# A change to a kernel

A Trainium2 kernel in raw Bass. Each change is traced through the code before it is run; then its result is given, and at the end why.

## The inputs

From the reference program:

~~~python
kernel_name = 'mk_dlrm_tower_d1_rec_r8_782db6'
~~~

The reference program's inputs, by name, type and shape:

~~~text
dense_ctx: float32 [2048, 16]
ids: int32 [2048, 32]
tbl_0: float32 [125000, 64]
tbl_1: float32 [1000, 64]
tbl_2: float32 [1000, 64]
tbl_3: float32 [1250, 64]
tbl_4: float32 [12500, 64]
tbl_5: float32 [1000, 64]
tbl_6: float32 [1250, 64]
tbl_7: float32 [12500, 64]
tbl_8: float32 [1250, 64]
tbl_9: float32 [1000, 64]
tbl_10: float32 [12500, 64]
tbl_11: float32 [1250, 64]
tbl_12: float32 [125000, 64]
tbl_13: float32 [125000, 64]
tbl_14: float32 [12500, 64]
tbl_15: float32 [12500, 64]
tbl_16: float32 [1000, 64]
tbl_17: float32 [12500, 64]
tbl_18: float32 [1000, 64]
tbl_19: float32 [1250, 64]
tbl_20: float32 [1000, 64]
tbl_21: float32 [12500, 64]
tbl_22: float32 [12500, 64]
tbl_23: float32 [1250, 64]
tbl_24: float32 [1000, 64]
tbl_25: float32 [1250, 64]
tbl_26: float32 [1000, 64]
tbl_27: float32 [1000, 64]
tbl_28: float32 [1000, 64]
tbl_29: float32 [1250, 64]
tbl_30: float32 [1000, 64]
tbl_31: float32 [1250, 64]
W_top1: float32 [544, 512]
b_top1: float32 [512]
W_top2: float32 [512, 256]
b_top2: float32 [256]
W_top3: float32 [256, 1]
L0_rec_kernels: float32 [496, 64, 64]
~~~

## The kernel

This version passes the check below.

~~~python
from contextlib import ExitStack
import concourse.bass as bass
from concourse import mybir
B, F, D = 2048, 32, 64
DENSE, H1, H2 = 16, 512, 256
P = 128
NQ = 8
QB = B // NQ
TILES = QB // P
STAGES = F // 2
GATHERS = 2 * TILES
GR = STAGES
HR = 8
XR = 2 * STAGES
IN_FLIGHT = 4
PR = 8
BA = 4
BD = 1
MR = 3
COLS = 4
YC = 4
YN = QB // YC
def pair_index(i, j):
    return i * F - i * (i + 1) // 2 + j - i - 1
TURNED = [(1, _m) for _m in range(4)] + [(2, _m) for _m in range(4)] + [(3, _m) for _m in range(8)]
NT = len(TURNED) * TILES
BY_VECTOR = [_i in (1, 5, 7, 11, 13, 16, 18, 20, 22, 25, 28, 31) for _i in range(NT)]
RANK = [sum(v == BY_VECTOR[_i] for v in BY_VECTOR[:_i]) for _i in range(NT)]
NTD = sum(BY_VECTOR)
NTA = NT - NTD
EVEN = []
_rest = []
for _a in range(STAGES):
    for _m in range(_a):
        if (_a // COLS, _m) not in TURNED:
            _rest.append((_a, _a, _m, _m))
        if len(_rest) == 2:
            EVEN.append(sorted(_rest, key=lambda e: e[2]))
            _rest = []
    if _a % COLS == COLS - 1:
        EVEN.append([(_b - 1, _b, _b - 1, _b) for _b in (_a - 2, _a)])
NE = len(EVEN)
GROUP = 4
NG = NE // GROUP
NS = NE + NT
FIRST = [min(s for s, e in enumerate(EVEN) if any(a in d for d in e)) for a in range(STAGES)]
TURNED_FIRST = [2, 2, 4, 4, 8, 10, 10, 12, 12, 13, 15, 15, 17, 17, 19, 20, 20, 21, 22, 23, 23, 24, 24, 25, 26, 26,
                26, 27, 28, 29, 29, 30]
TURNED_LATER = [0, 1, 3, 4, 6, 7, 8, 8, 9, 10, 11, 11, 12, 13, 17, 17, 18, 19, 19, 20, 20, 21, 21, 22, 22, 23, 23,
                24, 24, 26, 27, 30]
def order_of(turned_after):
    steps = []
    for e in range(NE):
        steps.append(("even", e))
        steps += [("turned", i) for i, at in enumerate(turned_after) if at == e]
    return steps
STEPS = [order_of(TURNED_FIRST)] + [order_of(TURNED_LATER)] * (NQ - 1)
STEP_OF = [{e: s for s, e in enumerate(steps)} for steps in STEPS]
K_AT = {}
_n = 0
for _what, _i in STEPS[0]:
    if _what == "even":
        K_AT[_what, _i] = _n
        _n += 2
    elif _i % TILES == 0:
        K_AT[_what, _i // TILES] = _n
        _n += COLS
NK = _n
LAST_TURNED = [{c: max(at["turned", i] for i in range(NT) if TURNED[i // TILES][0] == c) for c, _ in TURNED} for at in STEP_OF]
QUADS_OF_BLOCK = 16
GROUPS_OF_BLOCK = QUADS_OF_BLOCK // GROUP
NB = NG // GROUPS_OF_BLOCK
TURNED_OF_BLOCK = P // (4 * COLS)
ZB = len(TURNED) // TURNED_OF_BLOCK
ZTURNED, ZSHORT = NB, NB + ZB
NZ = NB + ZB + 1
SUM_ROWS = F
ZLAST = SUM_ROWS + DENSE
K_LOADS = [4, 4, 8] + [16] * 7
K_OF = [n for n, size in enumerate(K_LOADS) for _ in range(size)]
STAGES_AT_ONCE = [1] + [2] * (NQ - 1)
AHEAD, BEHIND = {}, {}
PLACED = (
    ("x", 0, BEHIND, -9, 1),
    ("x", 2, AHEAD, -2, -2),
    ("x", 4, BEHIND, -1, -1),
    ("x", 6, BEHIND, 3, -1),
    ("x", 8, BEHIND, 7, -1),
    ("x", 10, BEHIND, 11, 1),
    ("x", 12, BEHIND, 15, -2),
    ("x", 14, AHEAD, 18, -1),
    ("xsum", 0, AHEAD, 9, -2),
    ("t", 0, AHEAD, 6, -1),
    ("h1", 0, AHEAD, 10, 0),
    ("h1", 1, AHEAD, 13, -2),
    ("h1", 2, BEHIND, 19, 2),
    ("h1", 3, AHEAD, 21, 1),
    ("h2", 0, AHEAD, 22, 3),
    ("h2", 1, AHEAD, 25, 0),
    ("y", 0, BEHIND, 27, 1),
)
FIRST_AHEAD = (0, 0, 0, 1, 1, 1, 2, 5, 6, 8, 11, 12, 17, 19, 22, 25)
KEEP_Z_LATER = 4
KEPT_LATER = {(_what, _n): _later for _what, _n, _, _, _later in PLACED}
for _a in range(STAGES):
    AHEAD.setdefault((0, FIRST_AHEAD[_a]), []).append(("x", 0, _a))
for _q in range(1, NQ + 1):
    for _what, _n, _where, _e, _ in PLACED:
        if _what == "x":
            if _q < NQ:
                _where.setdefault(divmod(NE * _q + _e, NE), []).append(("x", _q, _n))
        elif NE * _q + _e < NE * NQ:
            _where.setdefault(divmod(NE * _q + _e, NE), []).append((_what, _q - 1, _n))
ORDER = [e for q in range(NQ) for s in range(NE) for e in AHEAD.get((q, s), []) + BEHIND.get((q, s), [])]
TAIL = [e for e in [("xsum", NQ - 1, 0)] if e not in ORDER] + [("t", NQ - 1, _b) for _b in range(ZB)]
ORDER += TAIL
PLACE = {e: n for n, e in enumerate(ORDER)}
SUM_BEHIND = (2, 4)
PIECE = 4 * COLS // len(SUM_BEHIND)
OF_SCALAR = [(_q, _n) for _q in range(NQ) for _kind, _n in STEPS[_q] if _kind == "turned" and not BY_VECTOR[_n]]
def sums_due(step):
    due = []
    for piece in reversed(range(len(SUM_BEHIND))):
        q, at = divmod(step - SUM_BEHIND[piece], NS)
        if 0 <= q < NQ and STEPS[q][at][0] == "turned" and not BY_VECTOR[STEPS[q][at][1]]:
            due.append((q, STEPS[q][at][1], piece))
    return due
SUMMED = {}
for _n, (_q, _i, _) in enumerate(e for _s in range(NQ * NS + max(SUM_BEHIND)) for e in sums_due(_s)):
    SUMMED[_q, _i] = _n + 1
KEEPS = {}
for _q in range(NQ):
    for _s, (_kind, _n) in enumerate(STEPS[_q]):
        if _kind == "even":
            _at = _q * NS + _s
            for _e in AHEAD.get((_q, _n), ()):
                KEEPS.setdefault(_at + (_q and KEPT_LATER.get((_e[0], _e[2]), 0) if _e[:2] != ("x", 0) else 0), []).append((0, _e))
            _g = _q * NG + _n // GROUP
            if _n % GROUP == GROUP - 1 and _g and _g % GROUPS_OF_BLOCK == 0:
                KEEPS.setdefault(_at + KEEP_Z_LATER, []).append((1, ("z",) + divmod(_g // GROUPS_OF_BLOCK - 1, NB)))
            for _e in BEHIND.get((_q, _n), ()):
                KEEPS.setdefault(_at + KEPT_LATER[_e[0], _e[2]], []).append((2, _e))
if ("xsum", NQ - 1, 0) in TAIL:
    KEEPS.setdefault(NQ * NS, []).append((3, ("xsum", NQ - 1, 0)))
KEEPS.setdefault(NQ * NS, []).append((3, ("z", NQ - 1, NB - 1)))
for _b in range(ZB):
    KEEPS.setdefault(NQ * NS + (1 if _b < ZB - 1 else max(SUM_BEHIND)), []).append((3, ("t", NQ - 1, _b)))
KEEPS = {_s: [e for _, e in sorted(_l, key=lambda k: k[0])] for _s, _l in KEEPS.items()}
VECTOR_SUMS_BEHIND = (7, 10, 11, 12, 13, 15, 17, 18, 19, 23, 24, 25, 26, 27, 28, 29, 30, 31)
def dlrm_tower(nc, ids, tables, kmat, dense_t, w1, b1, w2, b2, w3, out):
    fp32, i32 = mybir.dt.float32, mybir.dt.int32
    ALU = mybir.AluOpType
    ACT = mybir.ActivationFunctionType
    AX = mybir.AxisListType
    ctx = ExitStack()
    with ctx:
        def sb(name, shape, dt=fp32):
            return ctx.enter_context(nc.sbuf_tensor(name, shape, dt))
        def pb(name, shape, dt=fp32):
            return ctx.enter_context(nc.psum_tensor(name, shape, dt))
        def sem(name):
            return ctx.enter_context(nc.semaphore(name))
        k_sb = sb("k_sb", [P, NK, P])
        x_t = sb("x_t", [P, XR, QB])
        gathered = sb("gathered", [P, TILES, GR, 2 * D])
        x_half = sb("x_half", [P, HR, TILES, 2, D // 2])
        prod = sb("prod", [P, PR, 2, 2 * QB])
        turned_act = sb("turned_act", [P, BA, 2, COLS * P])
        turned_dve = sb("turned_dve", [P, BD, 2, COLS * P])
        z_turned = sb("z_turned", [P, 2, TILES, ZB * P])
        z_sb = sb("z_sb", [P, 2, NZ, QB])
        z_nat = sb("z_nat", [P, 2, TILES, SUM_ROWS])
        w1_sb = sb("w1_sb", [P, NZ, H1])
        w2_sb = sb("w2_sb", [P, H1 // P, H2])
        h1_sb = sb("h1_sb", [P, H1 // P, QB])
        h2_sb = sb("h2_sb", [P, H2 // P, QB])
        y_sb = sb("y_sb", [P, YN])
        idx = sb("idx", [P, NQ * STAGES * GATHERS], i32)
        ident = sb("ident", [P, P])
        sel = sb("sel", [P, 62])
        b1_sb = sb("b1_sb", [P, H1 // P])
        b2_sb = sb("b2_sb", [P, H2 // P])
        w3_sb = sb("w3_sb", [P, H2 // P])
        m_ps = pb("m_ps", [P, MR, 2, 512])
        acc = pb("acc", [P, 512])
        tr = pb("tr", [P, 2, 256])
        zeroed = sem("zeroed")
        consts_ready = sem("consts_ready")
        sel_zeroed = sem("sel_zeroed")
        z_zeroed = sem("z_zeroed")
        idx_loaded = sem("idx_loaded")
        k_loaded = [sem(f"k_loaded{n}") for n in range(len(K_LOADS))]
        small_loaded = sem("small_loaded")
        weights_loaded = sem("weights_loaded")
        dense_loaded = [sem(f"dense_loaded{r}") for r in range(2)]
        gather_landed = [sem(f"gather_landed{r}") for r in range(IN_FLIGHT)]
        tr_filled = sem("tr_filled")
        tr_kept = sem("tr_kept")
        step_done = sem("step_done")
        prod_ready = sem("prod_ready")
        reduced = sem("reduced")
        x_halved = sem("x_halved")
        x_summed = sem("x_summed")
        summed_act = sem("summed_act")
        summed_dve = sem("summed_dve")
        z_kept = sem("z_kept")
        h1_summed = sem("h1_summed")
        h1_ready = sem("h1_ready")
        h2_summed = sem("h2_summed")
        h2_ready = sem("h2_ready")
        y_summed = sem("y_summed")
        y_ready = sem("y_ready")
        y_stored = sem("y_stored")
        LAST = NQ - 1
        FIRST_K = STAGES * GATHERS
        def place(what, q, n):
            return PLACE[what, q, n] + 1
        def place_of_stage(q, a):
            return place("x", q, a - a % STAGES_AT_ONCE[q])
        def slot(q, a):
            return (q * STAGES + a) % XR
        block = ctx.enter_context(nc.Block())
        @block.gpsimd
        def _(pool):
            nc.gpsimd.memset(ident[:], 0.0).then_inc(zeroed, 1)
            pool.wait_ge(zeroed, 1)
            nc.gpsimd.affine_select(out=ident[:], in_=ident[:], compare_op=ALU.not_equal, fill=1.0,
                                    base=0, pattern=[[-1, P]], channel_multiplier=1).then_inc(consts_ready, 1)
            pool.wait_ge(idx_loaded, 16)
            def halve(k):
                G, n = divmod(k, GATHERS)
                t, f = divmod(n, 2)
                pool.wait_ge(gather_landed[k % IN_FLIGHT], (k // IN_FLIGHT + 1) * 16)
                if k < FIRST_K:
                    return
                if n == 0 and G - HR >= STAGES:
                    pool.wait_ge(x_summed, G - HR + 1)
                at = gathered[:, t, G % GR, f * D:(f + 1) * D]
                nc.gpsimd.tensor_tensor(x_half[:, G % HR, t, f, :], at[:, 0:D // 2], at[:, D // 2:D], ALU.add).then_inc(x_halved, 1)
            for k in range(NQ * STAGES * GATHERS):
                G, n = divmod(k, GATHERS)
                q, a = divmod(G, STAGES)
                t, f = divmod(n, 2)
                if k >= IN_FLIGHT:
                    halve(k - IN_FLIGHT)
                if n == 0 and G >= GR:
                    pool.wait_ge(tr_filled, place_of_stage(q - 1, a))
                    if q == 1:
                        pool.wait_ge(x_summed, G - GR + 1)
                    else:
                        pool.wait_ge(x_halved, (G - GR + 1) * GATHERS - FIRST_K)
                    if a // COLS in LAST_TURNED[q - 1]:
                        pool.wait_ge(prod_ready, (q - 1) * NS + LAST_TURNED[q - 1][a // COLS] + 1)
                nc.gpsimd.indirect_dma_start(
                    out=gathered[:, t, G % GR, f * D:(f + 1) * D], out_offset=None, in_=tables[2 * (STAGES - 1 - a) + f],
                    in_offset=bass.IndirectOffsetOnAxis(ap=idx[:, k:k + 1], axis=0),
                ).then_inc(gather_landed[k % IN_FLIGHT], 16)
            for k in range(NQ * STAGES * GATHERS - IN_FLIGHT, NQ * STAGES * GATHERS):
                halve(k)
        @block.sync
        def _(sp):
            sp.dma_start(idx[:], ids).then_inc(idx_loaded, 16)
            sp.dma_start(b1_sb[:], b1).then_inc(small_loaded, 16)
            sp.dma_start(b2_sb[:], b2).then_inc(small_loaded, 16)
            sp.dma_start(w3_sb[:], w3).then_inc(small_loaded, 16)
            at = 0
            for n, size in enumerate(K_LOADS):
                if n > 2:
                    sp.wait_ge(tr_kept, 3 * (n - 2) // 2)
                sp.dma_start(k_sb[:, at:at + size, :], kmat[:, at * P:(at + size) * P].rearrange("p (d n) -> p d n", n=P)).then_inc(k_loaded[n], 16)
                at += size
            sp.dma_start(w1_sb[:], w1.rearrange("(k p) n -> p k n", p=P)).then_inc(weights_loaded, 16)
            sp.dma_start(w2_sb[:], w2.rearrange("(k p) n -> p k n", p=P)).then_inc(weights_loaded, 16)
            sp.wait_ge(z_zeroed, 1)
            for q in range(NQ):
                if q >= 2:
                    sp.wait_ge(tr_kept, place("h1", q - 2, H1 // P - 1))
                sp.dma_start(z_sb[SUM_ROWS:ZLAST, q % 2, ZSHORT, :], dense_t[:, q * QB:(q + 1) * QB]).then_inc(dense_loaded[q % 2], 16)
                if q:
                    sp.wait_ge(tr_kept, place("y", q - 1, 0))
                    sp.dma_start(out[:, (q - 1) * QB:q * QB].rearrange("o (g n) -> (o g) n", n=YN), y_sb[0:P:32, :]).then_inc(y_stored, 16)
            sp.wait_ge(y_ready, 1)
            sp.dma_start(out[:, LAST * QB:NQ * QB].rearrange("o (g n) -> (o g) n", n=YN), y_sb[0:P:32, :]).then_inc(y_stored, 16)
            sp.wait_ge(y_stored, 16 * NQ)
        @block.scalar
        def _(act):
            def keep_x(q, a):
                act.wait_ge(tr_filled, place("x", q, a))
                n = STAGES_AT_ONCE[q]
                if q >= 2:
                    act.wait_ge(prod_ready, (q - 1) * NS)
                nc.scalar.activation(x_t[:, slot(q, a):slot(q, a) + n, :], tr[:, 0:n, :], ACT.Copy).then_inc(tr_kept, 1)
            def keep_h1(q, n):
                act.wait_ge(tr_filled, place("h1", q, n))
                nc.scalar.activation(h1_sb[:, n, :], tr[:, 0, :], ACT.Relu, bias=b1_sb[:, n:n + 1]).then_inc(tr_kept, 1)
            def keep_h2(q, n):
                act.wait_ge(tr_filled, place("h2", q, n))
                nc.scalar.activation(h2_sb[:, n, :], tr[:, 0, :], ACT.Relu, bias=b2_sb[:, n:n + 1]).then_inc(tr_kept, 1)
            def keep_y(q):
                act.wait_ge(tr_filled, place("y", q, 0))
                if q:
                    act.wait_ge(y_stored, 16 * q)
                nc.scalar.activation(y_sb[:], tr[:, 0, 0:YN], ACT.Copy).then_inc(tr_kept, 1)
            def keep_sums_of_x(q):
                act.wait_ge(tr_filled, place("xsum", q, 0))
                nc.scalar.activation(z_sb[0:SUM_ROWS, q % 2, ZSHORT, :], tr[0:SUM_ROWS, 0, :], ACT.Copy).then_inc(tr_kept, 1)
            def keep_turned(q):
                act.wait_ge(tr_filled, place("t", q, 0))
                nc.scalar.activation(z_sb[:, q % 2, ZTURNED:ZTURNED + ZB, :], tr[:, 0:ZB, :], ACT.Copy).then_inc(tr_kept, 1)
            def keep_block_of_turned(q, b):
                act.wait_ge(tr_filled, place("t", q, b))
                nc.scalar.activation(z_sb[:, q % 2, ZTURNED + b, :], tr[:, b, :], ACT.Copy).then_inc(tr_kept, 1)
            def keep_z(q, b):
                act.wait_ge(reduced, (q * NE + QUADS_OF_BLOCK * (b + 1)) // 2)
                nc.scalar.activation(z_sb[:, q % 2, b, :], acc[:, 0:QB], ACT.Copy).then_inc(z_kept, 1)
            def keep(what, q, n):
                if what == "x":
                    keep_x(q, n)
                elif what == "xsum":
                    keep_sums_of_x(q)
                elif what == "z":
                    keep_z(q, n)
                elif what == "t" and q == LAST:
                    keep_block_of_turned(q, n)
                elif what == "t":
                    keep_turned(q)
                elif what == "h1":
                    keep_h1(q, n)
                elif what == "h2":
                    keep_h2(q, n)
                else:
                    keep_y(q)
            def sum_turned(q, i, piece):
                c, t = divmod(i, TILES)
                act.wait_ge(prod_ready, q * NS + STEP_OF[q]["turned", i] + 1)
                for n in range(PIECE * piece, PIECE * (piece + 1)):
                    f, u = divmod(n, 2 * COLS)
                    row = turned_act[:, (q * NTA + RANK[i]) % BA, f, u * D:(u + 1) * D]
                    last = nc.scalar.activation(row, row, ACT.Copy,
                                                accum_out=z_turned[:, q % 2, t, 16 * c + n:16 * c + n + 1])
                last.then_inc(summed_act, 1)
            act.wait_ge(small_loaded, 48)
            for step in range(max(KEEPS) + 1):
                for what in KEEPS.get(step, ()):
                    keep(*what)
                for what in sums_due(step):
                    sum_turned(*what)
            for n in range(H1 // P):
                act.wait_ge(h1_summed, n + 1)
                nc.scalar.activation(h1_sb[:, n, :], m_ps[:, n // 2, n % 2, 0:QB], ACT.Relu,
                                     bias=b1_sb[:, n:n + 1]).then_inc(h1_ready, 1)
            for n in range(H2 // P):
                act.wait_ge(h2_summed, n + 1)
                nc.scalar.activation(h2_sb[:, n, :], m_ps[:, 2, n, 0:QB], ACT.Relu,
                                     bias=b2_sb[:, n:n + 1]).then_inc(h2_ready, 1)
            act.wait_ge(y_summed, 1)
            act.wait_ge(y_stored, 16 * LAST)
            nc.scalar.activation(y_sb[:], tr[:, 0, 0:YN], ACT.Copy).then_inc(y_ready, 1)
        @block.vector
        def _(dve):
            nc.vector.memset(sel[:], 0.0).then_inc(sel_zeroed, 1)
            dve.wait_ge(sel_zeroed, 1)
            nc.vector.memset(sel[0:D, 30:31], 1.0).then_inc(consts_ready, 1)
            nc.vector.memset(sel[D:P, 31:32], 1.0).then_inc(consts_ready, 1)
            nc.vector.memset(z_sb[:, :, ZSHORT, :], 0.0).then_inc(z_zeroed, 1)
            def sum_x(q, a, n):
                G = q * STAGES + a
                if q == 0:
                    for landed in gather_landed:
                        dve.wait_ge(landed, (G + n) * GATHERS // IN_FLIGHT * 16)
                    nc.vector.tensor_reduce(z_nat[:, 0, :, 2 * a:2 * a + 2],
                                            gathered[:, :, G % GR, :].rearrange("p t (f n) -> p t f n", n=D),
                                            axis=AX.X, op=ALU.add).then_inc(x_summed, 1)
                    return
                dve.wait_ge(x_halved, (G + n - STAGES) * GATHERS)
                if q >= 2 and a == 0:
                    dve.wait_ge(tr_filled, place("xsum", q - 2, 0))
                at = G % HR
                nc.vector.tensor_reduce(z_nat[:, q % 2, :, 2 * a:2 * a + 2 * n].rearrange("p t (s f) -> p s t f", f=2),
                                        x_half[:, at:at + n, :, :, :], axis=AX.X, op=ALU.add).then_inc(x_summed, n)
            def product(q, e):
                p, r, (one, two) = q * NS + STEP_OF[q]["even", e], q * NE + e, EVEN[e]
                dve.wait_ge(step_done, p + 1)
                if r >= PR:
                    dve.wait_ge(reduced, (r - PR) // 2 + 1)
                m, n = slot(q, one[2]), slot(q, two[2])
                if one[2] != one[3]:
                    other = x_t[:, m:m + 4, :].rearrange("p (e u) n -> p u e n", u=2)
                elif m == n:
                    other = x_t[:, m, :].unsqueeze(1).unsqueeze(1).to_broadcast([P, 2, 2, QB])
                else:
                    other = x_t[:, m:n + 1:n - m, :].unsqueeze(1).to_broadcast([P, 2, 2, QB])
                nc.vector.tensor_tensor(prod[:, r % PR, :, :].rearrange("p u (e n) -> p u e n", e=2),
                                        m_ps[:, p % MR, :, :].rearrange("p u (e n) -> p u e n", e=2),
                                        other, ALU.mult).then_inc(prod_ready, 1)
            def turned_product(q, i):
                c, t = divmod(i, TILES)
                p, first = q * NS + STEP_OF[q]["turned", i], COLS * TURNED[c][0]
                if t == 0 and q == 0:
                    for landed in gather_landed:
                        dve.wait_ge(landed, (first + COLS) * GATHERS // IN_FLIGHT * 16)
                elif t == 0:
                    dve.wait_ge(x_halved, (q * STAGES + first + COLS) * GATHERS - FIRST_K)
                dve.wait_ge(step_done, p + 1)
                if BY_VECTOR[i]:
                    r = q * NTD + RANK[i]
                    to = turned_dve[:, r % BD, :, :]
                    if r >= BD:
                        dve.wait_ge(summed_dve, r - BD + 1)
                else:
                    r = q * NTA + RANK[i]
                    to = turned_act[:, r % BA, :, :]
                    if r >= BA:
                        dve.wait_ge(summed_act, SUMMED[OF_SCALAR[r - BA]])
                at = (q * STAGES + first) % GR
                other = gathered[:, t, at:at + COLS, :].rearrange("p c n -> p (c n)").unsqueeze(1).to_broadcast([P, 2, COLS * P])
                nc.vector.tensor_tensor(to, m_ps[:, p % MR, :, :], other, ALU.mult).then_inc(prod_ready, 1)
            def sum_turned(q, i):
                c, t = divmod(i, TILES)
                dve.wait_ge(prod_ready, q * NS + STEP_OF[q]["turned", i] + 1)
                if q >= 2:
                    dve.wait_ge(tr_filled, place("t", q - 2, 0))
                nc.vector.tensor_reduce(z_turned[:, q % 2, t, 16 * c:16 * c + 16],
                                        turned_dve[:, (q * NTD + RANK[i]) % BD, :, :].rearrange("p f (u n) -> p f u n", n=D),
                                        axis=AX.X, op=ALU.add).then_inc(summed_dve, 1)
            waiting = []
            for q in range(NQ):
                for s, (kind, n) in enumerate(STEPS[q]):
                    if kind == "turned":
                        if BY_VECTOR[n] and len(waiting) == BD:
                            sum_turned(*waiting.pop(0))
                        turned_product(q, n)
                        if BY_VECTOR[n]:
                            waiting.append((q, n))
                        continue
                    for what, h, a in AHEAD.get((q, n), ()):
                        if what == "x":
                            sum_x(h, a, STAGES_AT_ONCE[h])
                    product(q, n)
                    if waiting and n in VECTOR_SUMS_BEHIND:
                        sum_turned(*waiting.pop(0))
                    for what, h, a in BEHIND.get((q, n), ()):
                        if what == "x":
                            sum_x(h, a, STAGES_AT_ONCE[h])
            for one in waiting:
                sum_turned(*one)
        @block.tensor
        def _(pe):
            pe.wait_ge(consts_ready, 3)
            def free_tr(what, q, n):
                if PLACE[what, q, n]:
                    pe.wait_ge(tr_kept, PLACE[what, q, n])
            def transpose(q, a):
                G, n = q * STAGES + a, STAGES_AT_ONCE[q]
                if q == 0:
                    for landed in gather_landed:
                        pe.wait_ge(landed, (G + n) * GATHERS // IN_FLIGHT * 16)
                else:
                    pe.wait_ge(x_halved, (G + n) * GATHERS - FIRST_K)
                free_tr("x", q, a)
                for c in range(n):
                    for t in range(TILES):
                        last = nc.tensor.transpose(tr[:, c, t * P:(t + 1) * P], gathered[:, t, (G + c) % GR, :], ident[:])
                last.then_inc(tr_filled, 1)
            def sums_of_x(q):
                pe.wait_ge(x_summed, (q + 1) * STAGES)
                for t in range(TILES):
                    last = nc.tensor.transpose(tr[0:SUM_ROWS, 0, t * P:(t + 1) * P], z_nat[:, q % 2, t, :], ident[:])
                last.then_inc(tr_filled, 1)
            def sums_of_turned(q):
                pe.wait_ge(summed_act, max(SUMMED[q, i] for i in range(NT) if not BY_VECTOR[i]))
                pe.wait_ge(summed_dve, (q + 1) * NTD)
                for b in range(ZB):
                    for t in range(TILES):
                        last = nc.tensor.transpose(tr[:, b, t * P:(t + 1) * P], z_turned[:, q % 2, t, b * P:(b + 1) * P], ident[:])
                last.then_inc(tr_filled, 1)
            def layer1(q, n, to, blocks, begin, end):
                for b in blocks:
                    last = nc.tensor.matmul(to, w1_sb[:, b, n * P:(n + 1) * P], z_sb[:, q % 2, b, :],
                                            start=(begin and b == blocks[0]), stop=(end and b == blocks[-1]))
                return last
            def sums_of_block(q, b):
                last_of_block = TURNED_OF_BLOCK * (b + 1) * TILES
                pe.wait_ge(summed_act, max(SUMMED[q, i] for i in range(last_of_block) if not BY_VECTOR[i]))
                pe.wait_ge(summed_dve, q * NTD + sum(BY_VECTOR[:last_of_block]))
                for t in range(TILES):
                    last = nc.tensor.transpose(tr[:, b, t * P:(t + 1) * P], z_turned[:, q % 2, t, b * P:(b + 1) * P], ident[:])
                last.then_inc(tr_filled, 1)
            def layer2(n, to, chunks=range(H1 // P)):
                for c in chunks:
                    last = nc.tensor.matmul(to, w2_sb[:, c, n * P:(n + 1) * P], h1_sb[:, c, :],
                                            start=(c == 0), stop=(c == H1 // P - 1))
                return last
            def layer3():
                for c in range(H2 // P):
                    for g in range(YC):
                        last = nc.tensor.matmul(tr[32 * g:32 * g + 1, 0, 0:YN], w3_sb[:, c:c + 1], h2_sb[:, c, g * YN:(g + 1) * YN],
                                                start=(c == 0), stop=(c == H2 // P - 1))
                return last
            def fill(what, q, n):
                if what == "x":
                    transpose(q, n)
                    return
                free_tr(what, q, n)
                if what == "xsum":
                    sums_of_x(q)
                elif what == "t" and q == LAST:
                    sums_of_block(q, n)
                elif what == "t":
                    sums_of_turned(q)
                elif what == "h1":
                    if n == 0:
                        pe.wait_ge(weights_loaded, 32)
                        pe.wait_ge(z_kept, (q + 1) * NB)
                        pe.wait_ge(dense_loaded[q % 2], 16 * (q // 2 + 1))
                    layer1(q, n, tr[:, 0, :], range(NZ), True, True).then_inc(tr_filled, 1)
                elif what == "h2":
                    pe.wait_ge(tr_kept, place("h1", q, H1 // P - 1))
                    layer2(n, tr[:, 0, :]).then_inc(tr_filled, 1)
                else:
                    pe.wait_ge(tr_kept, place("h2", q, H2 // P - 1))
                    layer3().then_inc(tr_filled, 1)
            def multiply(q, e):
                p, at = q * NS + STEP_OF[q]["even", e], K_AT["even", e]
                if q == 0:
                    pe.wait_ge(k_loaded[K_OF[at]], 16)
                for a in range(STAGES):
                    if FIRST[a] == e and (a == STAGES - 1 or FIRST[a + 1] != e):
                        pe.wait_ge(tr_kept, place_of_stage(q, a))
                if p >= MR:
                    pe.wait_ge(prod_ready, p - MR + 1)
                for n, (a0, a1, _, _) in enumerate(EVEN[e]):
                    nc.tensor.matmul(m_ps[:, p % MR, 0, n * QB:(n + 1) * QB], k_sb[0:D, at + n, :], x_t[0:D, slot(q, a0), :],
                                     start=True, stop=True)
                    last = nc.tensor.matmul(m_ps[:, p % MR, 1, n * QB:(n + 1) * QB], k_sb[D:P, at + n, :], x_t[D:P, slot(q, a1), :],
                                            start=True, stop=True)
                last.then_inc(step_done, 1)
            def multiply_turned(q, i):
                c, t = divmod(i, TILES)
                p, at, m = q * NS + STEP_OF[q]["turned", i], K_AT["turned", c], TURNED[c][1]
                if q == 0 and t == 0:
                    pe.wait_ge(k_loaded[K_OF[at]], 16)
                    pe.wait_ge(k_loaded[K_OF[at + COLS - 1]], 16)
                if t == 0:
                    pe.wait_ge(tr_kept, place_of_stage(q, m))
                pe.wait_ge(prod_ready, p - MR + 1)
                for f in range(2):
                    last = nc.tensor.matmul(m_ps[:, p % MR, f, :], x_t[f * D:(f + 1) * D, slot(q, m), t * P:(t + 1) * P],
                                            k_sb[f * D:(f + 1) * D, at:at + COLS, :].rearrange("p c n -> p (c n)"),
                                            start=True, stop=True)
                last.then_inc(step_done, 1)
            def reduce(q, g):
                if g % GROUPS_OF_BLOCK == 0 and (q or g):
                    pe.wait_ge(z_kept, q * NB + g // GROUPS_OF_BLOCK)
                for e in range(GROUP * g, GROUP * (g + 1)):
                    row = e % QUADS_OF_BLOCK
                    pe.wait_ge(prod_ready, q * NS + STEP_OF[q]["even", e] + 1)
                    for c in range(4):
                        n, u = divmod(c, 2)
                        last = nc.tensor.matmul(acc[c * 32:c * 32 + 32, 0:QB], sel[:, 30 - 2 * row:62 - 2 * row],
                                                prod[:, (q * NE + e) % PR, u, n * QB:(n + 1) * QB],
                                                start=(row == 0), stop=(row == QUADS_OF_BLOCK - 1))
                    if e % 2:
                        last.then_inc(reduced, 1)
            for q in range(NQ):
                for kind, n in STEPS[q]:
                    if kind == "turned":
                        multiply_turned(q, n)
                        continue
                    for what in AHEAD.get((q, n), ()):
                        fill(*what)
                    multiply(q, n)
                    if n % GROUP == GROUP - 1:
                        if n >= GROUP:
                            reduce(q, n // GROUP - 1)
                        elif q:
                            reduce(q - 1, NG - 1)
                    for what in BEHIND.get((q, n), ()):
                        fill(*what)
            reduce(LAST, NG - 1)
            if ("xsum", LAST, 0) in TAIL:
                fill("xsum", LAST, 0)
            fill("t", LAST, 0)
            def layer1_of_last(blocks, begin, end):
                for n in range(H1 // P):
                    done = layer1(LAST, n, m_ps[:, n // 2, n % 2, 0:QB], blocks, begin, end)
                    if end:
                        done.then_inc(h1_summed, 1)
            pe.wait_ge(z_kept, NQ * NB - 1)
            pe.wait_ge(prod_ready, NQ * NS)
            layer1_of_last(range(NB - 1), True, False)
            pe.wait_ge(dense_loaded[LAST % 2], 16 * (LAST // 2 + 1))
            pe.wait_ge(tr_kept, place("xsum", LAST, 0))
            pe.wait_ge(z_kept, NQ * NB)
            layer1_of_last((NB - 1, ZSHORT), False, False)
            fill("t", LAST, 1)
            layer1_of_last((ZTURNED,), False, False)
            pe.wait_ge(tr_kept, place("t", LAST, 1))
            layer1_of_last((ZTURNED + 1,), False, True)
            pe.wait_ge(h1_ready, H1 // P - 1)
            for n in range(H2 // P):
                layer2(n, m_ps[:, 2, n, 0:QB], range(H1 // P - 1))
            pe.wait_ge(h1_ready, H1 // P)
            for n in range(H2 // P):
                layer2(n, m_ps[:, 2, n, 0:QB], (H1 // P - 1,)).then_inc(h2_summed, 1)
            pe.wait_ge(h2_ready, H2 // P)
            pe.wait_ge(tr_kept, len(ORDER))
            layer3().then_inc(y_summed, 1)
def kernel(**inputs):
    import numpy as np
    import concourse.bacc as bacc
    from concourse.bass_utils import run_bass_kernel_spmd
    ids = np.asarray(inputs["ids"])
    k_in = np.asarray(inputs["L0_rec_kernels"])
    w1_in = np.asarray(inputs["W_top1"])
    ids_l = ids.reshape(NQ, TILES, P, STAGES, 2)[:, :, :, ::-1, :].transpose(2, 0, 3, 1, 4)
    k_l = np.zeros((P, NK, P), k_in.dtype)
    w1_l = np.zeros((NZ, P, H1), w1_in.dtype)
    def pair(i, j):
        p = pair_index(min(i, j), max(i, j))
        return (k_in[p] if i < j else k_in[p].T), w1_in[F + p]
    for e, doubles in enumerate(EVEN):
        b, row = divmod(e, QUADS_OF_BLOCK)
        for n, (a0, a1, u0, u1) in enumerate(doubles):
            for half, (a, u) in enumerate(((a0, u0), (a1, u1))):
                i = 2 * (STAGES - 1 - a) + half
                for t in range(2):
                    j = 2 * (STAGES - 1 - u) + t
                    if i == j or (u0 != u1 and t == half):
                        continue
                    k_l[half * D:half * D + D, K_AT["even", e] + n, t * D:t * D + D], w1_l[b, 32 * (2 * n + half) + 2 * row + t] = pair(i, j)
    for c, (block, m) in enumerate(TURNED):
        for half in range(2):
            i = 2 * (STAGES - 1 - m) + half
            for n in range(2 * COLS):
                a, t = COLS * block + n // 2, n % 2
                j = 2 * (STAGES - 1 - a) + t
                k_l[half * D:half * D + D, K_AT["turned", c] + n // 2, t * D:t * D + D], w1_l[ZTURNED + c // TURNED_OF_BLOCK, 16 * (c % TURNED_OF_BLOCK) + 8 * half + n] = pair(i, j)
    for f in range(F):
        w1_l[ZSHORT, F - 2 - 2 * (f // 2) + f % 2] = w1_in[f]
    w1_l[ZSHORT, SUM_ROWS:ZLAST] = w1_in[w1_in.shape[0] - DENSE:]
    arrays = {
        "ids": np.ascontiguousarray(ids_l).reshape(P, NQ * STAGES * GATHERS),
        "kmat": k_l.reshape(P, NK * P),
        "dense_t": np.ascontiguousarray(np.asarray(inputs["dense_ctx"]).T),
        "w1": w1_l.reshape(NZ * P, H1),
        "b1": np.ascontiguousarray(np.asarray(inputs["b_top1"]).reshape(H1 // P, P).T),
        "w2": np.ascontiguousarray(inputs["W_top2"]),
        "b2": np.ascontiguousarray(np.asarray(inputs["b_top2"]).reshape(H2 // P, P).T),
        "w3": np.ascontiguousarray(np.asarray(inputs["W_top3"]).reshape(H2 // P, P).T),
    }
    for f in range(F):
        arrays[f"tbl_{f}"] = np.ascontiguousarray(inputs[f"tbl_{f}"])
    nc = bacc.Bacc("TRN2", target_bir_lowering=False, num_devices=1)
    aps = {name: nc.dram_tensor(f"in_{name}", a.shape, mybir.dt.from_np(a.dtype), kind="ExternalInput").ap()
           for name, a in arrays.items()}
    out = nc.dram_tensor("out_y", (1, B), mybir.dt.float32, kind="ExternalOutput").ap()
    dlrm_tower(nc, aps["ids"], [aps[f"tbl_{f}"] for f in range(F)], aps["kmat"], aps["dense_t"],
               aps["w1"], aps["b1"], aps["w2"], aps["b2"], aps["w3"], out)
    r = run_bass_kernel_spmd(nc, [{f"in_{n}": a for n, a in arrays.items()}], core_ids=[0])
    return np.asarray(r.results[0]["out_y"]).reshape(B, 1)
~~~

## The check

Each version is built for the chip and then run in the instruction-level simulator with its race detector on. The run must end, and the outputs must be finite and agree with the reference within bounds. A version can fail by a data race, a semaphore race, a deadlock, NaN or inf, wrong values, a read of memory that it has not written, or a refusal by the build. The simulator fills memory that was never written with NaN and refuses most reads of bytes that still belong to an earlier tile.

## Change 1, to the kernel above

~~~diff
--- before.py
+++ after.py
@@ -89,7 +89,7 @@
     ("x", 10, BEHIND, 11, 1),
     ("x", 12, BEHIND, 15, -2),
     ("x", 14, AHEAD, 18, -1),
-    ("xsum", 0, AHEAD, 9, -2),
+    ("xsum", 0, AHEAD, -6, 1),
     ("t", 0, AHEAD, 6, -1),
     ("h1", 0, AHEAD, 10, 0),
     ("h1", 1, AHEAD, 13, -2),
~~~

### Trace

1. There is one hunk. In `PLACED`, `("xsum", 0, AHEAD, 9, -2)` becomes `("xsum", 0, AHEAD, -6, 1)`. It moves the transposes of `z_nat` into `tr` and the copy into `z_sb[0:32, q % 2, ZSHORT]`. It therefore touches `ORDER`, `PLACE`, `KEEPS`, `TAIL`, and the thresholds on `tr_filled`, `tr_kept` and `x_summed`.

2. New positions. `EVEN` has 56/2 = 28 entries plus 4 diagonal ones, so NE = 32 and NS = 64. `divmod(32*_q - 6, 32)` gives (q-1, 26), so the sums of tower q are filled ahead of even step 26 of tower q itself, where before it was (q+1, 9). For `_q` = 8, 250 < 256 holds, so ("xsum", 7, 0) now sits in `ORDER`. `TAIL` loses it, and both `if ("xsum", LAST, 0) in TAIL` tests skip it. It is filled exactly once per tower.

3. Does the ACT keep order still match the PE fill order? For later towers the step numbers are s(25)=54, s(26)=55, s(27)=57, s(30)=61, s(31)=63. The keeps are h2_1 at 54, xsum at 56, y at 58, x2 at 59 and x4 at 62. The fills run in the same order. For tower 0, s(22)=40, s(23)=42, s(25)=48, s(26)=50. The keeps are x14 at 40, x(1,0) at 43, x15 at 48, xsum at 50 (`_q and ...` gives 0), x(1,4) at 62 and x(1,2) at 61. The orders agree, so no cycle arises through `tr_kept`.

4. Is `z_sb[.., ZSHORT]` overwritten while an older tower reads it? The keep for tower q waits for `tr_filled` at its place. The h1 fills of tower q-2 stand in tower q-1 at steps 10 to 21, earlier on the in-order PE. `dense_t` lands on partitions 32:48, disjoint from 0:32. The `z_nat` reuse wait, `tr_filled, place("xsum", q - 2, 0)`, now refers to an earlier fill that is still the right reader. This is closed.

5. Does `pe.wait_ge(x_summed, (q + 1) * STAGES)` mean that tower q is fully summed? For q >= 1, the last sum `("x", q, 14)` is ahead of (q,18), and x(q+1,0) comes behind (q,23). The count reaches 16(q+1) exactly with stage 14/15. This is sound.

6. Tower 0 differs. `FIRST_AHEAD[15]` = 25 puts x(0,15) ahead of (0,25), while `("x", 0, BEHIND, -9, 1)` puts x(1,0) behind (0,23). The vector queue sums stage 14 (count 15), then x(1,0) with `.then_inc(x_summed, n)`, n = 2 (count 17), then x(0,15) (count 18). The PE wait for 16 is met at 17, before `z_nat[:, 0, :, 30:32]` has been written.

7. Does another wait on PE cover the sum of x(0,15)? On the vector engine that sum precedes the product of step 48, so `prod_ready` of at least 49 would be needed. Before xsum at step 50, PE has issued step 48 (wait 46) and the turned step 49, which waits `p - MR + 1` = 47. `reduce` at n = 23 reads e 16 to 19 only. `free_tr` waits for the keep of x(0,15), and `keep_x` for q = 0 waits only for `tr_filled`. ACT's earlier `sum_turned` calls lag by at least two steps, so they demand at most 46 for the product of step 45. `transpose(0, 15)` waits only for gathers. Nothing gives 49.

8. Before the change, the fill at (1,9) came after PE waits on `prod_ready` far above 49, which hid the loose threshold of 16. That cover is gone.

9. Likely timing: once `prod_ready` is 47, PE runs step 49 and then the transposes of `z_nat`. The vector engine still has product 47 and the reduction of stage 15 to do. The read and the write of columns 30 and 31 are unordered, and the read can well come first on bytes never written, which would also bring NaN.

10. Ranking: the failure is in tower 0 only. The increments of `x_summed` all come from one in-order queue, so the fault is not a semaphore race. The unordered pair, the vector write of `z_nat[:, 0, :, 30:32]` against the PE transpose read, exists on every schedule. The race detector should report it as a data race. An unwritten read or NaN is the second candidate.

Verdict before the run: it fails with a data race (chance of passing: 4 in 100).

### Result

The version failed with a data race.

~~~text
RaceCondition: Single-core race (core 0)
READ(z_nat) without proper synchronization with prior op WRITE(z_nat) which is DVE instruction #77, but this READ is only synchronized with DVE instructions through #75.
Prior Instruction I-6566 : DVE TensorReduce wait:S[gather_landed3]>=256 out=[dt.float32@z_nat_set+30:[[128, 128], [32, 2], [1, 2]]] in=[dt.float32@gathered_set+1920:[[4096, 128], [2048, 2], [64, 2], [1, 64]]] op=AluOpType.add axis=AxisListType.X  update:S[x_summed]++1
Current Instruction I-8946 :  PE Matmult wait:S[x_summed]>=16 out=[dt.float32@tr_set:[[512, 32], [1, 128]]] in=[dt.float32@ident_set:[[128, 128], [1, 128]], dt.float32@z_nat_set:[[128, 128], [1, 32]]] start_tensor_calc=True stop_tensor_calc=True is_transpose=True tile_size=(128, 32) tile_position=(0, 0) 
~~~

## Trying a fix

Steps 6 and 7 found it: DVE #77 is the stage 15 sum, writing `z_nat` from column 30. PE's `x_summed` wait for 16 passes at 17; `prod_ready` reaches only #75. Tower 0 needs 18. G = 31's like wait on Pool is covered by `LAST_TURNED[0][3]`.

~~~diff
--- before.py
+++ after.py
@@ -464,5 +464,5 @@
                 last.then_inc(tr_filled, 1)
             def sums_of_x(q):
-                pe.wait_ge(x_summed, (q + 1) * STAGES)
+                pe.wait_ge(x_summed, (q + 1) * STAGES + (q == 0) * STAGES_AT_ONCE[1])
                 for t in range(TILES):
                     last = nc.tensor.transpose(tr[0:SUM_ROWS, 0, t * P:(t + 1) * P], z_nat[:, q % 2, t, :], ident[:])
~~~

Tower 0 now waits for 15 + 2 + 1 = 18, reached only after the sum of stage 15; later towers keep their exact counts. The new risk is a deadlock at step 50, but that sum stands ahead of product 48 on the vector queue, and the products up to step 47 need only matmuls already issued and scalar sums due before step 50. A second fault behind the first, in the new keep order, weighs little. Chance of passing: 92 in 100.

The patched version passed the check.

The run confirms that tower 0's wait for 18 orders the read, with no deadlock; the patched version was not run on a chip. The patch cures the fault and gives up nothing of the move. "need only matmuls already issued and scalar sums" is false: these products also wait on `gather_landed` and `summed_dve`.

## Why change 1 failed

The deciding rule comes from the code: a wait on a count is met once the increments up to that count have been made, whichever tower they belong to. Before the change, the place (1,9) stood behind PE waits on `prod_ready` past step 48's product, which follows the reduction on the in-order queue. The Trainium skill's "Trainium Architecture — The Big Picture" says that engines run in parallel and synchronise only through semaphores, so a chip is exposed to stale or unwritten sums; not run.

The trace in hindsight. The verdict of a data race was right. Steps 6 and 7 decided it, and their counts hold: recounting gives steps 42, 48 and 50 for even entries 23, 25 and 26, and waits of 46 and 47 at steps 48 and 49. Step 7 is wrong that `transpose(0, 15)` waits only for gathers: it also waits on `tr_kept` through `free_tr`, for the keep of x(1,0), which does not give 49 either. Step 1 is wrong to list the thresholds on `x_summed` among what the change touches: none of them is computed from `PLACED`. The result settles that the reduction and the transpose are unordered. Whether the read comes first on a chip, raised in step 9, is not shown by the message; in this run it names the write as the prior instruction and the read as the current one. An early read and possible NaN would be consequences of the same pair. The patched version closes it with `xsum` still ahead of (0,26), so the new place was not itself the fault; the threshold was.

To carry over. When a consumer guarded by a cumulative semaphore count is moved earlier, list the producer queue's increments in order, including those for other rounds, and check that the threshold cannot be met before the last needed write, or that another wait ahead of the consumer covers that write. Check also which waits between the new place and the old one had covered a loose threshold.
